# A change to a kernel

A Trainium2 kernel in Tile for eight cores. Each change is traced through the code before it is run; then its result is given, and at the end why.

## The inputs

From the reference program:

~~~python
kernel_name = 'mk_adaln_d1_jaxref_r8_165f82'
~~~

The reference program's inputs, by name, type and shape, before any split over the cores:

~~~text
L0_attn_x: bfloat16 [4, 1024, 128]
L0_attn_Wq: bfloat16 [6, 128, 128]
L0_attn_bq: bfloat16 [6, 128]
L0_attn_Wk: bfloat16 [6, 128, 128]
L0_attn_bk: bfloat16 [6, 128]
L0_attn_Wv: bfloat16 [6, 128, 128]
L0_attn_bv: bfloat16 [6, 128]
L0_attn_Wo: bfloat16 [6, 128, 128]
L0_attn_bo: bfloat16 [6, 128]
L0_attn_W1: bfloat16 [6, 128, 512]
L0_attn_b1: bfloat16 [6, 512]
L0_attn_W2: bfloat16 [6, 512, 128]
L0_attn_b2: bfloat16 [6, 128]
L0_attn_ln1_g: bfloat16 [6, 128]
L0_attn_ln1_b: bfloat16 [6, 128]
L0_attn_ln2_g: bfloat16 [6, 128]
L0_attn_ln2_b: bfloat16 [6, 128]
L0_attn_lnf_g: bfloat16 [128]
L0_attn_lnf_b: bfloat16 [128]
L0_ffn_w_gate: bfloat16 [16, 128]
L0_ffn_w1_e: bfloat16 [16, 64, 128]
L0_ffn_w3_e: bfloat16 [16, 64, 128]
L0_ffn_w2_e: bfloat16 [16, 128, 64]
L0_ffn_w1_s: bfloat16 [128, 128]
L0_ffn_w3_s: bfloat16 [128, 128]
L0_ffn_w2_s: bfloat16 [128, 128]
L0_c: bfloat16 [4, 128]
L0_wmod: bfloat16 [128, 768]
~~~

## The kernel

This version passes the check below. Parts that the changes do not touch are left out, as marked.

~~~python
import ml_dtypes
import numpy as np
import concourse.bass as bass
import concourse.tile as tile
from concourse import mybir
from concourse.replica_groups import (
    CoreAddress,
    get_dma_mask_from_physical,
    logical_to_physical_core_id,
)
BF = mybir.dt.bfloat16
F32 = mybir.dt.float32
AF = mybir.ActivationFunctionType
ALU = mybir.AluOpType
AX = mybir.AxisListType
bf16 = ml_dtypes.bfloat16
L, D, HID, NQ = 6, 128, 512, 512
SCALE = 1.0 / float(np.sqrt(8.0))
BLOB = {k: (128 * i, 128) for i, k in enumerate(("ident", "cen", "inv", "mk", "vtm"))}
BAT = 0
DEN_MAX, DEN_MIN = 1e18, 1e-18
SHIFT = 32
EXPSET = "natural_log_exp_and_others"
def input_shard_spec():
    return {}
def _pos_encoding(S, Dm):
    pos = np.arange(S)
    level = np.frexp((pos + 1).astype(np.float64))[1] - 1
    coord = (pos >> level) / 2.0 ** level
    div = np.exp(np.arange(0, Dm, 2, dtype=np.float64) * -(np.log(10000.0) / Dm))
    ang = pos[:, None].astype(np.float64) * div[None, :]
    pe = np.zeros((S, Dm), np.float32)
    pe[:, 0::2] = (np.sin(ang) * coord[:, None]).astype(np.float32)
    pe[:, 1::2] = (np.cos(ang) * coord[:, None]).astype(np.float32)
    return pe
# ... lines 36 to 46 left out
    col = np.arange(128)
    mq = np.zeros((2, 128, 512), np.float32)
    for hg in range(2):
# ... lines 50 to 87 left out
def _leaves(half):
    out = []
    for j in range(32):
        free = 5 - bin(j).count("1")
        out.append((j + 32 * half, 8 << free))
    out.sort(key=lambda t: -t[1])
    return out
# ... lines 95 to 108 left out
def _redo(tc, ins, out, dram, cp, sh):
    nc = tc.nc
    V = nc.vector
    with tc.sbuf_pool(name="rp", bufs=1) as rp, tc.sbuf_pool(name="rw", bufs=2) as rw, tc.psum_pool(name="rpa", bufs=1) as pa, tc.psum_pool(name="rpb", bufs=2) as pb:
        def load(src, shape, nm, eng=nc.sync):
            t = rw.tile(shape, src.dtype, name=f"ld_{nm}", bufs=1)
            eng.dma_start(out=t[:], in_=src)
            return t
        def load32(src, shape, nm):
            t = load(src, shape, nm)
            o = rp.tile(shape, F32, name=f"r_{nm}")
            V.tensor_copy(o[:], t[:])
            return o
        def sb(shape, nm, dt=F32):
            return rp.tile(shape, dt, name=f"s_{nm}")
# ... lines 124 to 132 left out
        def bank(shape, nm="b"):
            return pb.tile(shape, F32, name=nm)
        def norm(src, dst):
            mu = rw.tile([128, 4], F32, name="mu")
            V.tensor_reduce(mu[:, 0:1], src, axis=AX.X, op=ALU.add)
            V.tensor_scalar(mu[:, 0:1], mu[:, 0:1], 1.0 / 128, None, op0=ALU.mult)
            V.tensor_scalar(dst, src, mu[:, 0:1], None, op0=ALU.subtract)
            sq = rw.tile([128, 128], F32, name="nsq")
            V.tensor_tensor(sq[:], dst, dst, op=ALU.mult)
            V.tensor_reduce(mu[:, 1:2], sq[:], axis=AX.X, op=ALU.add)
            nc.scalar.activation(mu[:, 2:3], mu[:, 1:2], AF.Sqrt, scale=1.0 / 128, bias=eps[:])
            V.reciprocal(mu[:, 3:4], mu[:, 2:3])
            V.tensor_scalar(dst, dst, mu[:, 3:4], None, op0=ALU.mult)
        def tr(src, dst):
            p = bank([128, 128])
            nc.tensor.matmul(p[:], src, id32[:], start=True, stop=True)
            V.tensor_copy(dst, p[:])
        H = sb([128, 8, 128], "H")
        X = sb([128, 8, 128], "X")
        with tc.For_i(0, 4, 1) as b:
# ... lines 153 to 170 left out
            for v in (ga, gb):
                sg = rw.tile([128, 128], F32, name="sg")
                V.tensor_scalar(sg[:], v, 0.0, 2.0, op0=ALU.is_ge, op1=ALU.mult)
                V.tensor_scalar(sg[:], sg[:], -1.0, None, op0=ALU.add)
                ab = rw.tile([128, 128], F32, name="ab")
# ... lines 176 to 183 left out
            with tc.For_i(0, 6, 1) as l:
# ... lines 185 to 194 left out
                qT, kT = sb([128, 8, 128], "qT"), sb([128, 8, 128], "kT")
# ... lines 196 to 204 left out
                with tc.For_i(0, 8, 1) as qt:
# ... lines 206 to 211 left out
                    at = sb([128, 128], "at")
                    for hd in range(16):
                        qm = rw.tile([128, 128], F32, name="qm")
                        V.tensor_scalar(qm[:], q1[:], hm16[:, hd:hd + 1], None, op0=ALU.mult)
                        S = pa.tile([128, 8, 128], F32, name="S")
                        for k2 in range(2):
                            nc.tensor.matmul(S[:, 4 * k2:4 * k2 + 4, :], qm[:], kT[:, 4 * k2:4 * k2 + 4, :], start=True, stop=True)
                        Sm = rw.tile([128, 8, 128], F32, name="Sm")
                        V.tensor_tensor(Sm[:], S[:], sm[:], op=ALU.mult)
                        st = rw.tile([128, 4], F32, name="st")
# ... lines 222 to 226 left out
                        PT = pa.tile([128, 8, 128], F32, name="PT")
                        for t in range(8):
                            nc.tensor.matmul(PT[:, t, :], Sm[:, t, :], id32[:], start=True, stop=True)
                        Ps = rw.tile([128, 8, 128], F32, name="Ps")
# ... lines 231 to 249 left out
                    G = sb([128, 4, 128], "G")
# ... lines 251 to 259 left out
                    h2 = sb([128, 128], "h2")
# ... lines 261 to 263 left out
            with tc.For_i(0, 8, 1) as qt:
# ... lines 265 to 300 left out
                sm_ = sb([128, 1], "smm")
# ... lines 302 to 310 left out
                po = pa.tile([128, 128], F32, name="po")
                for k in range(9):
# ... lines 313 to 318 left out
                    sg = rw.tile([128, 128], F32, name="sgl")
                    nc.scalar.activation(sg[:], p[:, 0, :], AF.Silu)
                    a1 = rw.tile([128, 128], F32, name="a1")
                    V.tensor_tensor(a1[:], p[:, 1, :], sg[:], op=ALU.mult)
                    a2 = rw.tile([128, 128], BF, name="a2")
# ... lines 324 to 333 left out
def kernel(tc: tile.TileContext, ins: dict, outs: list) -> None:
    nc = tc.nc
    C = _consts()
# ... lines 337 to 339 left out
    with contextlib.ExitStack() as es:
        cp = es.enter_context(tc.sbuf_pool(name="cp", bufs=1))
        phase = es.enter_context(contextlib.ExitStack())
        kp = phase.enter_context(tc.sbuf_pool(name="kp", bufs=1))
        wp = phase.enter_context(tc.sbuf_pool(name="wp", bufs=2))
        w1p = phase.enter_context(tc.sbuf_pool(name="w1p", bufs=1))
        pp = phase.enter_context(tc.sbuf_pool(name="pp", bufs=4))
# ... lines 347 to 350 left out
        def psm(shape, w=None):
            if w is None:
                flip[0] ^= 1
                w = flip[0]
            return pm.tile(shape, F32, name=f"m{w}")
        def qpat(ap, j):
            v = ap.rearrange("p (a b c d e f) -> p a b c d e f", a=2, b=2, c=2, d=2, e=2, f=8)
            idx = [slice(None)]
            for bit in (4, 3, 2, 1, 0):
                idx.append(0 if (j >> bit) & 1 else slice(None))
            idx.append(slice(None))
            return v[tuple(idx)].opt()
        pid = nc.sync.partition_id()
        f = pid % 2
# ... lines 365 to 367 left out
        vecs = cp.tile([128, 128], BF, name="vecs")
        nc.vector.memset(vecs[:], 0.0)
        names = (("L0_attn_bq", 6), ("L0_attn_bk", 6), ("L0_attn_bv", 6), ("L0_attn_bo", 6),
                 ("L0_attn_b2", 6), ("L0_attn_ln1_g", 6), ("L0_attn_ln1_b", 6), ("L0_attn_ln2_g", 6),
                 ("L0_attn_ln2_b", 6), ("L0_attn_lnf_g", 1), ("L0_attn_lnf_b", 1))
        for nm, n in names:
            off[nm] = row
            row += n
        def load_vec(nm, n, eng):
            src = ins[nm]
            src = src[:].rearrange("(o d) -> o d", o=1) if nm.startswith("L0_attn_lnf") else src[:, :]
            eng.dma_start(out=vecs[off[nm]:off[nm] + n, :], in_=src)
        cb = cp.tile([128, C["blob"].shape[1]], BF, name="cblob")
        nc.scalar.dma_start(out=cb[:], in_=dram["blob"][:, :])
        wmod = cp.tile([128, 768], BF, name="wmod")
        nc.scalar.dma_start(out=wmod[:], in_=ins["L0_wmod"][:, :])
        cvec = cp.tile([1, 128], BF, name="cvec")
        nc.sync.dma_start(out=cvec[:], in_=ins["L0_c"][bass.ds(bat, 1), :])
        xn = cp.tile([128, 4, 128], BF, name="xn")
# ... lines 387 to 390 left out
        def load_f(k, shape):
            t = cp.tile(shape, npdt[k], name=f"c_{k}")
            nc.sync.dma_start(out=t[:], in_=dram[k][bass.ds(f, 1), :, :].rearrange("o p q -> p (o q)"))
            cst[k] = t
        W = {}
        for nm in ("Wq", "Wk", "Wv", "Wo"):
            W[nm] = cp.tile([128, 6, 128], BF, name=f"w_{nm}")
        nc.sync.dma_start(out=W["Wk"][:, 0, :], in_=ins["L0_attn_Wk"][0, :, :])
        for nm, n in names[:3]:
            load_vec(nm, n, nc.sync)
# ... lines 401 to 404 left out
        msk = cp.tile([128, 10], F32, name="msk")
        nc.sync.dma_start(out=msk[:], in_=dram["msk"][:, :])
        cst["rmask"], cst["cmask"] = msk[:, 0:8], msk[:, 8:10]
        mbr = kp.tile([128, 2, 256], BF, name="mbr")
        W1 = kp.tile([128, 6, 512], BF, name="W1")
        W2 = kp.tile([128, 24, 128], BF, name="W2")
        b1m = kp.tile([128, 6, 512], BF, name="b1m")
        wn = {nm: cp.tile([128, 9, 128], BF, name=f"n_{nm}") for nm in ("w1", "w3", "w2")}
        wg = cp.tile([16, 128], BF, name="wg")
        cst["cen32"] = cp.tile([128, 128], F32, name="c_cen32")
        cst["sel"] = cp.tile([16, 1024], BF, name="c_sel")
        def loads_layer(l, after=None):
            out = []
            def ld(dst, src):
                d = nc.sync.dma_start(out=dst, in_=src)
                if after is not None:
                    sync_after(d, after)
                out.append(d)
            if l == 0:
                ld(mbr[:], dram["mbar"][:, :])
            else:
                for nm in ("Wk", "Wq", "Wv"):
                    ld(W[nm][:, l, :], ins[f"L0_attn_{nm}"][l, :, :])
            ld(W["Wo"][:, l, :], ins["L0_attn_Wo"][l, :, :])
            ld(W1[:, l, :], ins["L0_attn_W1"][l, :, :])
            ld(W2[:, 4 * l:4 * l + 4, :], ins["L0_attn_W2"][l, :, :].rearrange("(c p) d -> p c d", p=128))
            if l == 0:
                for nm, n in names[3:]:
                    load_vec(nm, n, nc.sync)
                ld(b1m[0:1, :, :], ins["L0_attn_b1"][:, :].rearrange("(o l) d -> o l d", o=1))
            return out
        def loads_moe(after):
            def ld(dst, src):
                sync_after(nc.sync.dma_start(out=dst, in_=src), after)
            ld(cst["cen32"][:], dram["cen32"][:, :])
            ld(cst["sel"][:], dram["sel"][:, :])
            ld(wg[:], ins["L0_ffn_w_gate"][:, :])
            for nm in ("w1", "w3"):
                ld(wn[nm][:, 0:8, :], ins[f"L0_ffn_{nm}_e"][:, :, :].rearrange("(k e) f h -> (e f) k h", e=2))
                ld(wn[nm][:, 8, :], ins[f"L0_ffn_{nm}_s"][:, :])
            ld(wn["w2"][:, 0:8, :].rearrange("h k (e f) -> h k e f", e=2), ins["L0_ffn_w2_e"][:, :, :].rearrange("(k e) h f -> h k e f", e=2))
            ld(wn["w2"][:, 8, :], ins["L0_ffn_w2_s"][:, :])
        def nosync_after(ins, prev):
            tc.add_manual_dep(ins.ins, prev.ins.name, mybir.DependencyInfo(mybir.DependencyClass.NoSync, mybir.DependencyReason.DATA), reason="order")
        def sync_after(ins_, prev):
            tc.add_manual_dep(ins_.ins, prev.ins.name, mybir.DependencyInfo(mybir.DependencyClass.Sync, mybir.DependencyReason.DATA), reason="order")
        ident, cen, rmask, cmask, vtm, mk, mq, inv = (cst[k] for k in ("ident", "cen", "rmask", "cmask", "vtm", "mk", "mq", "inv"))
        Kbd = [kp.tile([128, 32, 8, 16], BF, name=f"Kbd{h}") for h in range(2)]
        Vst = [kp.tile([128, 32, 2, 128], BF, name=f"Vst{h}") for h in range(2)]
        Vn = [kp.tile([128, 2, 2, 128], BF, name=f"Vn{h}") for h in range(2)]
        nc.vector.memset(Vst[0][:, :, :, 0:64].rearrange("p j h c -> p (j h) c"), 0.0)
        nc.gpsimd.memset(b1m[:].rearrange("p l d -> p (l d)").bitcast(F32), 0.0)
        ones = cp.tile([128, 512], BF, name="ones")
        nc.gpsimd.memset(ones[:], 1.0)
        epsc = cp.tile([128, 1], F32, name="epsc")
        nc.vector.memset(epsc[:], 1e-5)
        tiny = cp.tile([128, 1], BF, name="tiny")
        nc.vector.memset(tiny[:], 2.0 ** -SHIFT)
        shc = cp.tile([128, 1], F32, name="shc")
        nc.vector.memset(shc[:], -SHIFT * float(np.log(2.0)))
        nc.scalar.preload_act_table_set(EXPSET)
        vc = cp.tile([128, 64], F32, name="vcol")
        vcb = cp.tile([128, 64], BF, name="vcolb")
        pv = psm([128, 128])
        pc = psm([128, 1])
        nc.tensor.matmul(pc[:], cvec[:], ident[0:1, 0:1], start=True, stop=True)
        def col(nm, i=0):
            return vc[:, off[nm] + i:off[nm] + i + 1]
        t1 = cp.tile([128, 1], F32, name="t1")
        nc.scalar.activation(t1[:], pc[:], AF.Exp, scale=-1.0)
        nc.vector.tensor_scalar(t1[:], t1[:], 1.0, None, op0=ALU.add)
        nc.vector.reciprocal(t1[:], t1[:])
        sc = cp.tile([128, 1], F32, name="sc")
        nc.vector.tensor_tensor(sc[:], t1[:], pc[:], op=ALU.mult)
        shl = cp.tile([128, 2], BF, name="shl")
# ... lines 480 to 484 left out
        mod = cp.tile([128, 6], F32, name="mod")
        nc.vector.tensor_reduce(mod[:], pmod[:], axis=AX.X, op=ALU.add)
        sa, sb_ = mod[:, 0:1], mod[:, 3:4]
        ca1 = cp.tile([128, 1], F32, name="ca1")
        last_mod = nc.vector.tensor_scalar(ca1[:], mod[:, 1:2], 1.0, None, op0=ALU.add)
        pesa = cst["pe"]
        def ln_rstd(rc, pvar, n):
            sq = wp.tile([128, 256], BF, name="sq")
            nc.scalar.activation(sq[:, 0:n], rc, AF.Square)
            nc.tensor.matmul(pvar, inv, sq[:, 0:n], start=True, stop=True, skip_group_check=True)
            ln = w1p.tile([128, 256], F32, name="lnv")
            nc.scalar.activation(ln[:, 0:n], pvar, AF.Ln, bias=epsc[:])
            rs = wp.tile([128, 256], F32, name="rstd")
            last = nc.scalar.activation(rs[:, 0:n], ln[:, 0:n], AF.Exp, scale=-0.5)
            return rs, last
        xT = cp.tile([128, 512], BF, name="xT")
        pt = psm([128, 512])
# ... lines 502 to 506 left out
        for hf in range(2):
            q = slice(256 * hf, 256 * hf + 256)
            prc = psm([128, 512])
            nc.tensor.matmul(prc[:, 0:256], cen, xT[:, q], start=True, stop=True, skip_group_check=True)
            rs, _ = ln_rstd(prc[:, 0:256], prc[:, 256:512], 256)
            h0 = w1p.tile([128, 256], F32, name="tmpy")
            nc.vector.scalar_tensor_tensor(h0[:], prc[:, 0:256], ca1[:], rs[:], op0=ALU.mult, op1=ALU.mult)
            t = wp.tile([128, 256], BF, name=f"hx{hf}")
            nc.vector.scalar_tensor_tensor(t[:], h0[:], sa, pesa[:, q], op0=ALU.add, op1=ALU.add)
            hx.append(t)
        nc.tensor.matmul(pv[:, 0:32], vecs[0:32, :], ident[0:32, 0:32], start=True, stop=True)
        nc.vector.tensor_copy(vc[:, 0:18], pv[:, 0:18])
        def late_mod():
            cb1 = cp.tile([128, 1], F32, name="cb1")
            nc.vector.tensor_scalar(cb1[:], mod[:, 4:5], 1.0, None, op0=ALU.add)
            gab = [cb1]
            for k, nm in ((2, "ga"), (5, "gb")):
                sg = cp.tile([128, 1], F32, name=f"sg{nm}")
                nc.vector.tensor_scalar(sg[:], mod[:, k:k + 1], 0.0, 2.0, op0=ALU.is_ge, op1=ALU.mult)
                nc.vector.tensor_scalar(sg[:], sg[:], -1.0, None, op0=ALU.add)
                ab = cp.tile([128, 1], F32, name=f"ab{nm}")
                nc.vector.tensor_scalar(ab[:], mod[:, k:k + 1], -1.0, 0.25, op0=ALU.mult, op1=ALU.max)
                nc.vector.tensor_tensor(ab[:], ab[:], mod[:, k:k + 1], op=ALU.max)
                g = cp.tile([128, 1], F32, name=f"g{nm}")
                nc.vector.tensor_tensor(g[:], ab[:], sg[:], op=ALU.mult)
                gab.append(g)
            return gab
        alpha, beta = cst["pe"][:, 512:513], cst["pe"][:, 513:514]
        alpha1 = cp.tile([128, 1], F32, name="alpha1")
        nc.vector.tensor_scalar(alpha1[:], alpha, 1.0, None, op0=ALU.add)
        alpha1 = alpha1[:]
        for h in range(2):
            if h:
                nosync_after(nc.vector.memset(Vst[1][:, :, :, 0:64].rearrange("p j h c -> p (j h) c"), 0.0), last_mod)
            nc.gpsimd.tensor_scalar(Vn[h][:, :, :, 64:128].rearrange("p t g x -> p (t g) x"), ones[:, 0:256].rearrange("p (a x) -> p a x", a=4), alpha1, None, op0=ALU.mult)
            (nc.gpsimd if h == 0 else nc.vector).tensor_copy(Vst[h][:, :, :, 64:128].rearrange("p j h c -> p (j h) c"), vtm[:, 64:128].unsqueeze(1).broadcast_to([128, 64, 64]))
        hrem = [[cp.tile([128, 256], BF, name=f"hrem{h}{i}") for i in range(2)] for h in range(2)]
        recv = cp.tile([128, 7, 514], BF, name="recv")
        okt = cp.tile([128, 2, 256], F32, name="okt")
        nc.gpsimd.memset(okt[:], 1.0)
        Wvp = cp.tile([128, 6, 4, 2, 16], BF, name="Wvp")
        Wva = cp.tile([128, 6, 128], BF, name="Wva")
        hsum = cp.tile([128, 4], F32, name="hsum")
        hsb = cp.tile([128, 2], BF, name="hsb")
        vsA = cp.tile([128, 2], F32, name="vsA")
        vsB = cp.tile([128, 2], F32, name="vsB")
# ... lines 553 to 555 left out
        bqkv = cp.tile([128, 3, 6], F32, name="bqkv")
        bkm = cp.tile([128, 6, 8], F32, name="bkm")
        Woc = cp.tile([128, 6, 128], BF, name="Woc")
        cb2 = cp.tile([128, 6, 2], F32, name="cb2")
        cv = cp.tile([128, 13, 128], BF, name="cv")
        bvb = cp.tile([128, 6], BF, name="bvb")
        def vb(nm, i):
            return vcb[:, off[nm] + i:off[nm] + i + 1]
        def late_vectors():
            pv = psm([128, 128])
            nc.tensor.matmul(pv[:, 0:64], vecs[0:64, :], ident[0:64, 0:64], start=True, stop=True)
            nc.vector.tensor_copy(vc[:, 18:56], pv[:, 18:56])
            nc.vector.tensor_copy(vcb[:, 0:56], vc[:, 0:56])
        def prep_weights(l, early):
            if early:
                for hg in range(2):
                    nc.gpsimd.tensor_copy(Wvp[:, l, :, hg, :], W["Wv"][:, l, 64 * hg:64 * hg + 64].rearrange("p (g x) -> p g x", g=4))
                nc.gpsimd.tensor_scalar(Wva[:, l, :], W["Wv"][:, l, :], alpha, None, op0=ALU.mult)
                src = vc[:, off["L0_attn_bq"]:off["L0_attn_bq"] + 18].rearrange("p (k l) -> p k l", k=3)[:, :, l:l + 1]
                if l:
                    pb = psm([128, 4])
                    b = vb("L0_attn_ln2_b", l - 1)
                    for k, nm in enumerate(("Wq", "Wk", "Wv")):
                        nc.tensor.matmul(pb[:, k:k + 1], W[nm][:, l, :], b, start=True, stop=True, skip_group_check=True)
                    nc.vector.tensor_tensor(bqkv[:, :, l:l + 1], src, pb[:, 0:3].unsqueeze(2), op=ALU.add)
                else:
                    nc.vector.tensor_copy(bqkv[:, :, l:l + 1], src)
                nc.vector.tensor_scalar(bkm[:, l, :], rmask, bqkv[:, 1, l:l + 1], None, op0=ALU.mult)
                return
            nc.vector.tensor_copy(bvb[:, l:l + 1], bqkv[:, 2, l:l + 1])
            pbo = psm([128, 4])
            nc.tensor.matmul(pbo[:, 0:1], W["Wo"][:, l, :], bvb[:, l:l + 1], start=True, stop=True)
            nc.vector.tensor_tensor(cb2[:, l, 0:1], pbo[:, 0:1], col("L0_attn_bo", l), op=ALU.add)
            if l:
                nc.vector.tensor_tensor(cb2[:, l, 0:1], cb2[:, l, 0:1], col("L0_attn_ln2_b", l - 1), op=ALU.add)
            nc.vector.tensor_tensor(cb2[:, l, 1:2], col("L0_attn_b2", l), col("L0_attn_ln1_b", l), op=ALU.add)
            rsum = wp.tile([128, 5], F32, name="rsum")
            nosync_after(nc.vector.tensor_copy(rsum[:, 0:1], epsc[:]), marks[(l, 1)])
            nc.vector.tensor_reduce(rsum[:, 4:5], W["Wo"][:, l, :], axis=AX.X, op=ALU.add)
            nc.vector.tensor_reduce(rsum[:, 0:4], W2[:, 4 * l:4 * l + 4, :], axis=AX.X, op=ALU.add)
            nc.vector.tensor_scalar(rsum[:], rsum[:], 1.0 / 128, None, op0=ALU.mult)
            nc.gpsimd.tensor_scalar(cv[:, 2 * l, :], cen, cb2[:, l, 0:1], None, op0=ALU.mult)
            nc.gpsimd.tensor_tensor(Woc[:, l, :], W["Wo"][:, l, :], rsum[:, 4:5].broadcast_to([128, 128]), op=ALU.subtract)
            nc.gpsimd.tensor_scalar(cv[:, 2 * l + 1, :], cen, cb2[:, l, 1:2], None, op0=ALU.mult)
            nc.gpsimd.tensor_tensor(W2[:, 4 * l:4 * l + 4, :], W2[:, 4 * l:4 * l + 4, :], rsum[:, 0:4].unsqueeze(2).broadcast_to([128, 4, 128]), op=ALU.subtract)
            pb1 = psm([128, 512])
            nc.tensor.matmul(pb1[0:1, :], vb("L0_attn_ln1_b", l), W1[:, l, :], start=True, stop=True)
            nc.vector.tensor_tensor(b1m[0:1, l, :], pb1[0:1, :], b1m[0:1, l, :], op=ALU.add)
            if l == L - 1:
                nc.gpsimd.tensor_scalar(cv[:, 12, :], cen, col("L0_attn_ln2_b", 5), None, op0=ALU.mult)
        def ln_out(pr, g, out):
            rs, last = ln_rstd(pr[:, 0:256], pr[:, 256:512], 256)
            nc.vector.scalar_tensor_tensor(out, pr[:, 0:256], g, rs[:, 0:256], op0=ALU.mult, op1=ALU.mult)
            return last
        def exchange(src, dst):
            with tc.collective(replica_groups=[list(range(8))], sems=1, shared_outs=[dst[:]], entry=tile.Entry(first=tile.TO_THE_HBM_SIBLING, own="first")) as cc:
                n = None
                for arm in tc.SwitchCoreId([mybir.EngineType.Pool], n=128):
                    me = logical_to_physical_core_id(arm.logical, 0)
                    to = logical_to_physical_core_id(arm.logical ^ 1, 0)
                    peer = CoreAddress.from_physical(to)
                    mask = get_dma_mask_from_physical(me, to)
                    n = mask.bit_count()
                    cc.remote_dma(dst[:], src[:], remote_sem=cc.sems[0], pid=peer.pnc, routing_id=peer.rid, dma_engine_mask=mask)
                return cc.wait_inc(cc.sems[0], n, acquire=[dst[:]], expected_ns=1500)
        qTs = {}
        marks = {}
        kmm = [None]
        act_after, last_exp = [None], [None]
        def prep(l, hf):
            own, rem = hx[hf], hrem[hf][l % 2]
            kb, vs, vn = Kbd[hf], Vst[hf], Vn[hf]
            exchange(own, rem)
            wv = Wvp[:, l, :, :, :].rearrange("p g h x -> p (g h x)")
            bk = bqkv[:, 1, l:l + 1]
            kT = wp.tile([128, 32, 2, 8], BF, name="kT")
            vt = wp.tile([128, 32, 2, 8], BF, name="vt")
            qT = wp.tile([128, 256], BF, name=f"qT{hf}")
            qTs[hf] = qT
            pk = psm([128, 512], hf)
            km = nc.tensor.matmul(pk[:, 0:256], W["Wk"][:, l, :], own[:], start=True, stop=True, skip_group_check=True)
            if hf == 0:
                kmm[0] = km
            nc.scalar.activation(kT[:, :, 0, :], pk[:, 0:256].rearrange("p (j k) -> p j k", k=8), AF.Identity, bias=bk)
            pq = pn.tile([128, 2, 256], F32, name=f"nd{hf}")
            nc.tensor.matmul(pq[:, 0, :], W["Wq"][:, l, :], own[:], start=True, stop=True, skip_group_check=True)
            nc.tensor.matmul(pq[:, 1, :], wv, own[:], start=True, stop=True, skip_group_check=True)
            nc.scalar.activation(qT[:], pq[:, 0, :], AF.Identity, bias=bqkv[:, 0, l:l + 1])
            nc.scalar.activation(vt[:, :, 0, :], pq[:, 1, :].rearrange("p (j k) -> p j k", k=8), AF.Copy)
            nc.tensor.matmul(pk[:, 256:512], W["Wk"][:, l, :], rem[:], start=True, stop=True, skip_group_check=True)
            nc.vector.tensor_scalar(kT[:, :, 1, :], pk[:, 256:512].rearrange("p (j k) -> p j k", k=8), bk, None, op0=ALU.add)
            kflat = kT[:].rearrange("p j s k -> p j (s k)")
            lk = la = None
            for a in range(8):
                if a >= 6:
                    la = nc.scalar.activation(kb[:, :, a, :].rearrange("p j (s k) -> p s j k", s=2), pk[:].rearrange("p (s j k) -> p s j k", s=2, k=8),
                                         AF.Identity, bias=bkm[:, l, a:a + 1], scale=rmask[:, a:a + 1])
                else:
                    lk = nc.vector.tensor_scalar(kb[:, :, a, :], kflat, rmask[:, a:a + 1], None, op0=ALU.mult)
            pv = psm([128, 512], hf)
            nc.tensor.matmul(pv[:, 0:256], wv, rem[:], start=True, stop=True, skip_group_check=True)
            nc.scalar.activation(vt[:, :, 1, :], pv[:, 0:256].rearrange("p (j k) -> p j k", k=8), AF.Copy)
            vx = wp.tile([128, 32, 32], BF, name="vx")
            vin = vt[:].rearrange("p j s k -> p j (s k)").unsqueeze(2).broadcast_to([128, 32, 2, 16])
            tr = nc.vector.transpose(vx[:].rearrange("p j (c k) -> p j c k", c=2), vin)
            nosync_after(tr, lk)
            marks[(l, hf)] = tr
            for g in range(4):
                for a2 in range(2):
                    a = 2 * g + a2
                    src = vx[32 * g:32 * g + 32, :, :].rearrange("p j (hg a d) -> p j hg a d", hg=2, a=2)[:, :, :, a2, :]
                    nc.vector.tensor_scalar(vs[32 * g:32 * g + 32, :, :, 8 * a:8 * a + 8], src, cmask[32 * g:32 * g + 32, a2:a2 + 1], None, op0=ALU.mult)
            pn_ = pn.tile([128, 2, 256], F32, name=f"nd{hf}")
            for t in range(2):
                o = pn_[:, 0, 128 * t:128 * t + 128]
                nc.tensor.matmul(o, own[:, 128 * t:128 * (t + 1)], Wva[:, l, :], start=True, stop=False, skip_group_check=True)
                nc.tensor.matmul(o, rem[:, 128 * t:128 * (t + 1)], W["Wv"][:, l, :], start=False, stop=True, skip_group_check=True)
            vcopy = nc.vector.tensor_copy(vn[:, :, :, 0:64], pn_[:, 0, :].rearrange("p (t g x) -> p t g x", g=2, t=2))
            nosync_after(vcopy, tr)
            nc.vector.tensor_reduce(hsum[:, 2 * hf:2 * hf + 1], own[:], axis=AX.X, op=ALU.add)
            if hf:
                nc.vector.tensor_reduce(hsum[:, 3:4], rem[:], axis=AX.X, op=ALU.add)
        nds = {}
        def umul(l, qh, kh, first):
            if first:
                nds[qh] = pn.tile([128, 2, 256], F32, name=f"nd{qh}")
            nd = nds[qh]
            vn = Vn[kh]
            for c in range(2):
                for hg in range(2):
                    nc.tensor.matmul(nd[:, hg, :], vn[:, c, hg, :], mbr[:, c, :], start=(first and c == 0 and hg == 0), stop=False, skip_group_check=True)
        def ucst(l):
            t = wp.tile([128, 2], F32, name="hst")
            nc.vector.tensor_tensor(t[:, 0:1], hsum[:, 0:1], hsum[:, 2:3], op=ALU.add)
            nc.vector.tensor_scalar(hsb[:, 0:1], t[:, 0:1], beta, None, op0=ALU.mult)
            nc.vector.tensor_tensor(t[:, 1:2], hsum[:, 2:3], hsum[:, 3:4], op=ALU.add)
            nc.vector.tensor_scalar(t[:, 1:2], t[:, 1:2], 2.0 ** -SHIFT, None, op0=ALU.mult)
            nc.vector.scalar_tensor_tensor(hsb[:, 1:2], hsum[:, 0:1], beta, t[:, 1:2], op0=ALU.mult, op1=ALU.add)
            pu = psm([64, 4], 1)
            for hg in range(2):
                nc.tensor.matmul(pu[:, 2 * hg:2 * hg + 2], W["Wv"][:, l, 64 * hg:64 * hg + 64], hsb[:], start=True, stop=True, skip_group_check=True)
            pv2 = pu[:].rearrange("p (g q) -> p g q", g=2)
            nc.vector.tensor_copy(vsA[0:64, :], pv2[:, :, 0])
            nc.vector.tensor_copy(vsB[0:64, :], pv2[:, :, 1])
        def scores(i, kh, qh, ch):
            kb, qT = Kbd[kh], qTs[qh]
            n = sum(x[1] for x in ch)
            S = ps.tile([128, 2, 512], F32, name="S")
            for hg in range(2):
                r = slice(64 * hg, 64 * hg + 64)
                mm = nc.tensor.matmul(S[:, hg, 0:n], mk[r, :], mq[r, 0:n], start=True, stop=False, skip_group_check=True)
                nosync_after(mm, kmm[0])
            o = 0
            for k, (j, m) in enumerate(ch):
                for hg in range(2):
                    r = slice(64 * hg, 64 * hg + 64)
                    nc.tensor.matmul(S[:, hg, o:o + m], kb[r, j, :, :].rearrange("p a k -> p (a k)"), qpat(qT[r, :], j), start=False, stop=False, skip_group_check=True)
                o += m
            P = pp.tile([128, 2, 512], BF, name="P")
            e = nc.scalar.activation(P[:, :, 0:n], S[:, :, 0:n], AF.Exp, scale=SCALE, bias=shc[:])
            if act_after[0] is not None:
                nosync_after(e, act_after[0])
            last_exp[0] = e
            return P
        def av(kh, qh, ch, P):
            nd, vs = nds[qh], Vst[kh]
            for hg in range(2):
                o = 0
                for (j, n) in ch:
                    nc.tensor.matmul(qpat(nd[:, hg, :], j), vs[:, j, hg, :], P[:, hg, o:o + n], start=False, stop=False, skip_group_check=True)
                    o += n
        def post1(l, hf, after=None):
            nd = nds[hf]
            atT = wp.tile([128, 256], BF, name="atT")
            lnd = w1p.tile([128, 2, 256], F32, name="lnd")
            rd = w1p.tile([128, 2, 256], F32, name="rd")
            for hg in range(2):
                ln0 = nc.scalar.activation(lnd[64:128, hg, :], nd[64:128, hg, :], AF.Ln, bias=vs_[hf][64:128, hg:hg + 1])
                if after is not None:
                    nosync_after(ln0, after)
            for hg in range(2):
                nc.scalar.activation(rd[64:128, hg, :], lnd[64:128, hg, :], AF.Exp, scale=-1.0)
                nc.vector.scalar_tensor_tensor(atT[64 * hg:64 * hg + 64, :], nd[0:64, hg, :], vs_[hf][0:64, hg:hg + 1], rd[64:128, hg, :], op0=ALU.add, op1=ALU.mult)
            den = nd[64:128, :, :]
            nc.vector.scalar_tensor_tensor(okt[64:128, :, :], den, DEN_MAX, okt[64:128, :, :], op0=ALU.is_le, op1=ALU.mult)
            if hf == 0:
                nc.vector.scalar_tensor_tensor(okt[64:128, :, 0:1], den[:, :, 0:1], DEN_MIN, okt[64:128, :, 0:1], op0=ALU.is_ge, op1=ALU.mult)
            pr = psm([128, 512], hf)
            nc.tensor.matmul(pr[:, 0:256], cen, hx[hf][:], start=True, stop=False, skip_group_check=True)
            nc.tensor.matmul(pr[:, 0:256], cv[:, 2 * l, :], ones[:, 0:256], start=False, stop=False, skip_group_check=True)
            nc.tensor.matmul(pr[:, 0:256], Woc[:, l, :], atT[:], start=False, stop=True, skip_group_check=True)
            h1 = wp.tile([128, 256], BF, name=f"h1{hf}")
            last = ln_out(pr, col("L0_attn_ln1_g", l), h1[:])
            return h1, last
        def ffn1(l, h1):
            F = ps.tile([128, 2, 512], F32, name="S")
            for c in range(4):
                o = F[:, c // 2, 256 * (c % 2):256 * (c % 2) + 256]
                nc.tensor.matmul(o, b1m[:, l, 128 * c:128 * (c + 1)], ones[:, 0:256], start=(c % 2 == 0), stop=False, skip_group_check=True)
            for c in range(4):
                o = F[:, c // 2, 256 * (c % 2):256 * (c % 2) + 256]
                nc.tensor.matmul(o, W1[:, l, 128 * c:128 * (c + 1)], h1[:], start=False, stop=True, skip_group_check=True)
            return F
        def gelu(F):
            G = wp.tile([128, 2, 512], BF, name="gelu")
            return G, nc.scalar.activation(G[:], F[:], AF.Gelu)
        def post2(l, hf, h1, G):
            pr = psm([128, 512], hf)
            nc.tensor.matmul(pr[:, 0:256], cen, h1[:], start=True, stop=False, skip_group_check=True)
            nc.tensor.matmul(pr[:, 0:256], cv[:, 2 * l + 1, :], ones[:, 0:256], start=False, stop=False, skip_group_check=True)
            for c in range(4):
                nc.tensor.matmul(pr[:, 0:256], W2[:, 4 * l + c, :], G[:, c // 2, 256 * (c % 2):256 * (c % 2) + 256], start=False, stop=(c == 3), skip_group_check=True)
            h2 = wp.tile([128, 256], BF, name=f"hx{hf}")
            last = ln_out(pr, col("L0_attn_ln2_g", l), h2[:])
            hx[hf] = h2
            return last
        prep_weights(0, True)
        prep(0, 0)
        loads_layer(0)
        CH = _chunks(0)
        gab = []
        laterB = lambda: prep(0, 1)
        for l in range(L):
            work = [(0, 0, c) for c in CH] + [(0, 1, c) for c in CH] + [(1, 0, c) for c in CH[::-1]]
            pend = []
            for i, w in enumerate(work):
# ... lines 782 to 784 left out
                if i == 2:
# ... lines 786 to 788 left out
                    if l + 1 < L:
                        loads_layer(l + 1, marks[(l, 1)])
                    else:
                        loads_moe(marks[(l, 1)])
                    umul(l, 0, 0, True)
                if i == 5:
                    prep_weights(l, False)
                    if l + 1 < L:
                        prep_weights(l + 1, True)
                    umul(l, 1, 0, True)
                if i == 10:
                    ucst(l)
                    hB, l1B = post1(l, 1)
                if i == 9:
                    umul(l, 0, 1, False)
                if len(pend) > 2:
                    av(*pend.pop(0))
            while pend:
                av(*pend.pop(0))
            hA, lastA = post1(l, 0)
            FB = ffn1(l, hB)
            FA = ffn1(l, hA)
            GB, gB = gelu(FB)
            nosync_after(gB, lastA)
            GA, gA = gelu(FA)
            nosync_after(gA, gB)
            pre = nc.scalar.preload_act_table_set(EXPSET)
            nosync_after(pre, gA)
            post2(l, 0, hA, GA)
            if l + 1 < L:
                prep(l + 1, 0)
                def laterB(l=l, hB=hB, GB=GB):
                    post2(l, 1, hB, GB)
                    prep(l + 1, 1)
            else:
                post2(l, 1, hB, GB)
        cb1, ga, gb = gab
        nc.gpsimd.memset(recv[:].rearrange("p r d -> p (r d)").bitcast(F32), 0.0)
        wT = {}
        for nm in ("w1", "w3", "w2"):
            wT[nm] = cp.tile([128, 9, 128], BF, name=f"t_{nm}")
# ... lines 830 to 837 left out
        wgT = cp.tile([128, 16], F32, name="wgT")
        nc.vector.tensor_copy(wgT[:], pg[:])
        Aa = cp.tile([128, 1], F32, name="Aa")
        nc.vector.tensor_tensor(Aa[:], ga[:], col("L0_attn_lnf_g"), op=ALU.mult)
        Ab = cp.tile([128, 1], F32, name="Ab")
        nc.vector.tensor_tensor(Ab[:], ga[:], col("L0_attn_lnf_b"), op=ALU.mult)
        x2 = cp.tile([128, 512], F32, name="x2")
        hm = cp.tile([128, 512], F32, name="hm")
        hmb = cp.tile([128, 512], BF, name="hmb")
        for hf in range(2):
            q = slice(256 * hf, 256 * hf + 256)
            pr = psm([128, 512])
            nc.tensor.matmul(pr[:, 0:256], cen, hx[hf][:], start=True, stop=False, skip_group_check=True)
            nc.tensor.matmul(pr[:, 0:256], cv[:, 12, :], ones[:, 0:256], start=False, stop=True, skip_group_check=True)
            y = w1p.tile([128, 256], F32, name="tmpy")
            ln_out(pr, Aa[:], y[:])
            nc.vector.scalar_tensor_tensor(x2[:, q], y[:], Ab[:], xT[:, q], op0=ALU.add, op1=ALU.add)
            pr = psm([128, 512])
            nc.tensor.matmul(pr[:, 0:256], cst["cen32"][:], x2[:, q], start=True, stop=True, skip_group_check=True)
            y = w1p.tile([128, 256], F32, name="tmpy")
            ln_out(pr, cb1[:], y[:])
            nc.vector.tensor_scalar(hm[:, q], y[:], sb_, None, op0=ALU.add)
            nc.vector.tensor_copy(hmb[:, q], hm[:, q])
# ... lines 861 to 863 left out
        s = cp.tile([128, 4, 4, 4], F32, name="gs")
        sf = s[:].rearrange("p t g e -> p (t g e)")
        nc.scalar.activation(sf, pg[:].rearrange("p t e -> p (t e)"), AF.Exp, scale=-1.0)
        nc.vector.tensor_scalar(sf, sf, 1.0, None, op0=ALU.add)
        nc.vector.reciprocal(sf, sf)
        def top2(v, n, nm, cp=cp):
            mx = cp.tile([128, n, 2], F32, name=f"mx{nm}")
            mn = cp.tile([128, n, 2], F32, name=f"mn{nm}")
# ... lines 872 to 874 left out
            top = cp.tile([128, n], F32, name=f"top{nm}")
            sec = cp.tile([128, n], F32, name=f"sec{nm}")
# ... lines 877 to 879 left out
            nc.vector.tensor_tensor(sec[:], sec[:], mn[:, :, 0], op=ALU.max)
            return top, sec
        t1_, t2_ = top2(s[:].rearrange("p t g e -> p (t g) e"), 16, "a")
        gsc = cp.tile([128, 4, 4], F32, name="gsc")
        nc.vector.tensor_tensor(gsc[:].rearrange("p t g -> p (t g)"), t1_[:], t2_[:], op=ALU.add)
        _, gth = top2(gsc[:], 4, "b")
        al = cp.tile([128, 4, 4], F32, name="al")
        nc.vector.tensor_tensor(al[:], gsc[:], gth[:].unsqueeze(2).broadcast_to([128, 4, 4]), op=ALU.is_ge)
        ms = cp.tile([128, 4, 16], F32, name="ms")
        nc.vector.tensor_tensor(ms[:].rearrange("p t (g e) -> p (t g) e", g=4), s[:].rearrange("p t g e -> p (t g) e"),
                                al[:].rearrange("p t g -> p (t g)").unsqueeze(2).broadcast_to([128, 16, 4]), op=ALU.mult)
        t8 = cp.tile([128, 4, 8], F32, name="t8")
        for t in range(4):
            nc.vector.max(t8[:, t, :], ms[:, t, :])
        se = cp.tile([128, 4, 16], F32, name="se")
        nc.vector.tensor_tensor(se[:], ms[:], t8[:, :, 3:4].broadcast_to([128, 4, 16]), op=ALU.is_ge)
        nc.vector.tensor_tensor(se[:], se[:], ms[:], op=ALU.mult)
        sm = cp.tile([128, 4], F32, name="sm")
# ... lines 898 to 900 left out
        cmb = cp.tile([128, 4, 16], BF, name="cmb")
# ... lines 902 to 905 left out
        ct = cp.tile([16, 512], BF, name="ct")
        nc.vector.tensor_copy(ct[:], pct[:])
        po = pn.tile([128, 512], F32, name="nd0")
        sel = cst["sel"]
        for k in range(9):
            S = ps.tile([128, 2, 512], F32, name="S")
            nc.tensor.matmul(S[:, 0, :], wT["w1"][:, k, :], hmb[:], start=True, stop=True)
            nc.tensor.matmul(S[:, 1, :], wT["w3"][:, k, :], hmb[:], start=True, stop=True)
            sg = w1p.tile([128, 512], BF, name="sgl")
            nc.scalar.activation(sg[:], S[:, 0, :], AF.Silu)
            a1 = wp.tile([128, 512], BF, name="a1")
            nc.vector.tensor_tensor(a1[:], S[:, 1, :], sg[:], op=ALU.mult)
            if k < 8:
                pcb = psm([128, 512])
                nc.tensor.matmul(pcb[:], sel[:, 128 * k:128 * (k + 1)], ct[:], start=True, stop=True)
                a2 = wp.tile([128, 512], BF, name="a2")
                nc.vector.tensor_tensor(a2[:], pcb[:], a1[:], op=ALU.mult)
            else:
                a2 = a1
            nc.tensor.matmul(po[:], wT["w2"][:, k, :], a2[:], start=(k == 0), stop=(k == 8))
        oT = cp.tile([128, 512], BF, name="oT")
# ... lines 927 to 930 left out
        on = cp.tile([128, 514], BF, name="on")
        okm = cp.tile([128, 1], F32, name="okm")
# ... lines 933 to 936 left out
        rows = out[:, :, :].rearrange("b (f t p) d -> (b f) p t d", f=2, p=128)
        with tc.collective(replica_groups=[list(range(8))], sems=1, shared_outs=[recv[:]]) as cc:
            for arm in tc.SwitchCoreId([mybir.EngineType.Pool], n=128):
                rank = arm.logical % 8
                base = arm.logical - rank
                me = logical_to_physical_core_id(arm.logical, 0)
                if rank == 0:
                    tot = 0
                    for r in range(1, 8):
                        tot += get_dma_mask_from_physical(logical_to_physical_core_id(base + r, 0), me).bit_count()
                    cc.wait_entry_barrier(synchronizes=[recv[:]])
                    cc.wait_inc(cc.sems[0], tot, acquire=[recv[:]])
                else:
                    to = logical_to_physical_core_id(base, 0)
                    peer = CoreAddress.from_physical(to)
                    cc.remote_dma(recv[:, rank - 1, :], on[:], remote_sem=cc.sems[0], pid=peer.pnc, routing_id=peer.rid,
                                  dma_engine_mask=get_dma_mask_from_physical(me, to))
        nc.sync.dma_start(out=rows[0], in_=on[:, 0:512].rearrange("p (t d) -> p t d", d=128))
        for r in range(1, 8):
            eng = nc.sync if r % 2 else nc.scalar
            eng.dma_start(out=rows[r], in_=recv[:, r - 1, 0:512].rearrange("p (t d) -> p t d", d=128))
        fl = cp.tile([128, 1], F32, name="fl")
        nc.vector.tensor_reduce(fl[:], recv[:, :, 512:513].rearrange("p r o -> p (r o)"), axis=AX.X, op=ALU.max)
        nc.vector.tensor_tensor(fl[:], fl[:], on[:, 512:513], op=ALU.add)
        flb = cp.tile([128, 1], BF, name="flb")
# ... lines 962 to 964 left out
        fli = cp.tile([1, 1], mybir.dt.int32, name="fli")
# ... lines 966 to 971 left out
~~~

## The check

Each version is built for the chip and then run in the instruction-level simulator with its race detector on. The run must end, and the outputs must be finite and agree with the reference within bounds. A version can fail by a data race, a semaphore race, a deadlock, NaN or inf, wrong values, a read of memory that it has not written, or a refusal by the build. The simulator fills memory that was never written with NaN and refuses most reads of bytes that still belong to an earlier tile. Tile gives a tile its slot at its first write; tiles of one tag take their slots in the order in which the code first writes them, while other ready work may be reordered; a deadlock over slots is found when the kernel is built.

## Change 1, to the kernel above

~~~diff
--- before.py
+++ after.py
@@ -488,9 +488,12 @@
         ca1 = cp.tile([128, 1], F32, name="ca1")
         last_mod = nc.vector.tensor_scalar(ca1[:], mod[:, 1:2], 1.0, None, op0=ALU.add)
         pesa = cst["pe"]
-        def ln_rstd(rc, pvar, n):
+        def ln_rstd(rc, pvar, n, dve=False):
             sq = wp.tile([128, 256], BF, name="sq")
-            nc.scalar.activation(sq[:, 0:n], rc, AF.Square)
+            if dve:
+                nc.vector.tensor_tensor(sq[:, 0:n], rc, rc, op=ALU.mult)
+            else:
+                nc.scalar.activation(sq[:, 0:n], rc, AF.Square)
             nc.tensor.matmul(pvar, inv, sq[:, 0:n], start=True, stop=True, skip_group_check=True)
             ln = w1p.tile([128, 256], F32, name="lnv")
             nc.scalar.activation(ln[:, 0:n], pvar, AF.Ln, bias=epsc[:])
@@ -599,12 +602,13 @@
             nc.gpsimd.tensor_scalar(cv[:, 2 * l + 1, :], cen, cb2[:, l, 1:2], None, op0=ALU.mult)
             nc.gpsimd.tensor_tensor(W2[:, 4 * l:4 * l + 4, :], W2[:, 4 * l:4 * l + 4, :], rsum[:, 0:4].unsqueeze(2).broadcast_to([128, 4, 128]), op=ALU.subtract)
             pb1 = psm([128, 512])
-            nc.tensor.matmul(pb1[0:1, :], vb("L0_attn_ln1_b", l), W1[:, l, :], start=True, stop=True)
+            mm = nc.tensor.matmul(pb1[0:1, :], vb("L0_attn_ln1_b", l), W1[:, l, :], start=True, stop=True)
+            nosync_after(mm, smm[0])
             nc.vector.tensor_tensor(b1m[0:1, l, :], pb1[0:1, :], b1m[0:1, l, :], op=ALU.add)
             if l == L - 1:
                 nc.gpsimd.tensor_scalar(cv[:, 12, :], cen, col("L0_attn_ln2_b", 5), None, op0=ALU.mult)
-        def ln_out(pr, g, out):
-            rs, last = ln_rstd(pr[:, 0:256], pr[:, 256:512], 256)
+        def ln_out(pr, g, out, dve=False):
+            rs, last = ln_rstd(pr[:, 0:256], pr[:, 256:512], 256, dve)
             nc.vector.scalar_tensor_tensor(out, pr[:, 0:256], g, rs[:, 0:256], op0=ALU.mult, op1=ALU.mult)
             return last
         def exchange(src, dst):
@@ -617,10 +621,10 @@
                     mask = get_dma_mask_from_physical(me, to)
                     n = mask.bit_count()
                     cc.remote_dma(dst[:], src[:], remote_sem=cc.sems[0], pid=peer.pnc, routing_id=peer.rid, dma_engine_mask=mask)
-                return cc.wait_inc(cc.sems[0], n, acquire=[dst[:]], expected_ns=1500)
+                return cc.wait_inc(cc.sems[0], n, acquire=[dst[:]], expected_ns=900)
         qTs = {}
         marks = {}
-        kmm = [None]
+        kmm, smm = [None], [None]
         act_after, last_exp = [None], [None]
         def prep(l, hf):
             own, rem = hx[hf], hrem[hf][l % 2]
@@ -628,32 +632,36 @@
             exchange(own, rem)
             wv = Wvp[:, l, :, :, :].rearrange("p g h x -> p (g h x)")
             bk = bqkv[:, 1, l:l + 1]
-            kT = wp.tile([128, 32, 2, 8], BF, name="kT")
+            kT = wp.tile([128, 2, 32, 8], BF, name="kT")
             vt = wp.tile([128, 32, 2, 8], BF, name="vt")
             qT = wp.tile([128, 256], BF, name=f"qT{hf}")
             qTs[hf] = qT
             pk = psm([128, 512], hf)
-            km = nc.tensor.matmul(pk[:, 0:256], W["Wk"][:, l, :], own[:], start=True, stop=True, skip_group_check=True)
-            if hf == 0:
-                kmm[0] = km
-            nc.scalar.activation(kT[:, :, 0, :], pk[:, 0:256].rearrange("p (j k) -> p j k", k=8), AF.Identity, bias=bk)
+            nc.tensor.matmul(pk[:, 0:256], W["Wk"][:, l, :], own[:], start=True, stop=True, skip_group_check=True)
+            nc.scalar.activation(kT[:, 0, :, :], pk[:, 0:256].rearrange("p (j k) -> p j k", k=8), AF.Identity, bias=bk)
             pq = pn.tile([128, 2, 256], F32, name=f"nd{hf}")
             nc.tensor.matmul(pq[:, 0, :], W["Wq"][:, l, :], own[:], start=True, stop=True, skip_group_check=True)
             nc.tensor.matmul(pq[:, 1, :], wv, own[:], start=True, stop=True, skip_group_check=True)
             nc.scalar.activation(qT[:], pq[:, 0, :], AF.Identity, bias=bqkv[:, 0, l:l + 1])
             nc.scalar.activation(vt[:, :, 0, :], pq[:, 1, :].rearrange("p (j k) -> p j k", k=8), AF.Copy)
-            nc.tensor.matmul(pk[:, 256:512], W["Wk"][:, l, :], rem[:], start=True, stop=True, skip_group_check=True)
-            nc.vector.tensor_scalar(kT[:, :, 1, :], pk[:, 256:512].rearrange("p (j k) -> p j k", k=8), bk, None, op0=ALU.add)
-            kflat = kT[:].rearrange("p j s k -> p j (s k)")
-            lk = la = None
+            lk = None
+            def bd(s, a, act):
+                o = kb[:, :, a, 8 * s:8 * s + 8]
+                if act:
+                    return nc.scalar.activation(o, pk[:, 256 * s:256 * s + 256].rearrange("p (j k) -> p j k", k=8), AF.Identity, bias=bkm[:, l, a:a + 1], scale=rmask[:, a:a + 1])
+                return nc.vector.tensor_scalar(o, kT[:, s, :, :], rmask[:, a:a + 1], None, op0=ALU.mult)
             for a in range(8):
-                if a >= 6:
-                    la = nc.scalar.activation(kb[:, :, a, :].rearrange("p j (s k) -> p s j k", s=2), pk[:].rearrange("p (s j k) -> p s j k", s=2, k=8),
-                                         AF.Identity, bias=bkm[:, l, a:a + 1], scale=rmask[:, a:a + 1])
-                else:
-                    lk = nc.vector.tensor_scalar(kb[:, :, a, :], kflat, rmask[:, a:a + 1], None, op0=ALU.mult)
+                bd(0, a, False)
+            km = nc.tensor.matmul(pk[:, 256:512], W["Wk"][:, l, :], rem[:], start=True, stop=True, skip_group_check=True)
+            if hf == 0:
+                kmm[0] = km
+            nc.vector.tensor_scalar(kT[:, 1, :, :], pk[:, 256:512].rearrange("p (j k) -> p j k", k=8), bk, None, op0=ALU.add)
+            for a in range(8):
+                r = bd(1, a, a >= 5)
+                if a < 5:
+                    lk = r
             pv = psm([128, 512], hf)
-            nc.tensor.matmul(pv[:, 0:256], wv, rem[:], start=True, stop=True, skip_group_check=True)
+            vrm = nc.tensor.matmul(pv[:, 0:256], wv, rem[:], start=True, stop=True, skip_group_check=True)
             nc.scalar.activation(vt[:, :, 1, :], pv[:, 0:256].rearrange("p (j k) -> p j k", k=8), AF.Copy)
             vx = wp.tile([128, 32, 32], BF, name="vx")
             vin = vt[:].rearrange("p j s k -> p j (s k)").unsqueeze(2).broadcast_to([128, 32, 2, 16])
@@ -668,7 +676,8 @@
             pn_ = pn.tile([128, 2, 256], F32, name=f"nd{hf}")
             for t in range(2):
                 o = pn_[:, 0, 128 * t:128 * t + 128]
-                nc.tensor.matmul(o, own[:, 128 * t:128 * (t + 1)], Wva[:, l, :], start=True, stop=False, skip_group_check=True)
+                vmm = nc.tensor.matmul(o, own[:, 128 * t:128 * (t + 1)], Wva[:, l, :], start=True, stop=False, skip_group_check=True)
+                nosync_after(vmm, vrm)
                 nc.tensor.matmul(o, rem[:, 128 * t:128 * (t + 1)], W["Wv"][:, l, :], start=False, stop=True, skip_group_check=True)
             vcopy = nc.vector.tensor_copy(vn[:, :, :, 0:64], pn_[:, 0, :].rearrange("p (t g x) -> p t g x", g=2, t=2))
             nosync_after(vcopy, tr)
@@ -709,7 +718,7 @@
             for k, (j, m) in enumerate(ch):
                 for hg in range(2):
                     r = slice(64 * hg, 64 * hg + 64)
-                    nc.tensor.matmul(S[:, hg, o:o + m], kb[r, j, :, :].rearrange("p a k -> p (a k)"), qpat(qT[r, :], j), start=False, stop=False, skip_group_check=True)
+                    smm[0] = nc.tensor.matmul(S[:, hg, o:o + m], kb[r, j, :, :].rearrange("p a k -> p (a k)"), qpat(qT[r, :], j), start=False, stop=False, skip_group_check=True)
                 o += m
             P = pp.tile([128, 2, 512], BF, name="P")
             e = nc.scalar.activation(P[:, :, 0:n], S[:, :, 0:n], AF.Exp, scale=SCALE, bias=shc[:])
@@ -766,7 +775,7 @@
             for c in range(4):
                 nc.tensor.matmul(pr[:, 0:256], W2[:, 4 * l + c, :], G[:, c // 2, 256 * (c % 2):256 * (c % 2) + 256], start=False, stop=(c == 3), skip_group_check=True)
             h2 = wp.tile([128, 256], BF, name=f"hx{hf}")
-            last = ln_out(pr, col("L0_attn_ln2_g", l), h2[:])
+            last = ln_out(pr, col("L0_attn_ln2_g", l), h2[:], True)
             hx[hf] = h2
             return last
         prep_weights(0, True)
@@ -798,11 +807,12 @@
                     umul(l, 1, 0, True)
                 if i == 10:
                     ucst(l)
-                    hB, l1B = post1(l, 1)
                 if i == 9:
                     umul(l, 0, 1, False)
                 if len(pend) > 2:
                     av(*pend.pop(0))
+                if i == 11:
+                    hB, l1B = post1(l, 1)
             while pend:
                 av(*pend.pop(0))
             hA, lastA = post1(l, 0)
~~~

### Trace

1. The hunks, in order.
 - `ln_rstd` gains `dve`. When it is set, `sq` (SBUF, tag sq) is written by `nc.vector.tensor_tensor(sq[:, 0:n], rc, rc, op=ALU.mult)`.
 - In `prep_weights`, the `pb1` matmul gets a NoSync edge from `smm[0]`.
 - `ln_out` passes `dve` on.
 - In `exchange`, `expected_ns` goes from 1500 to 900.
 - The list `smm` is new.
 - In `prep`, `kT` becomes [128, 2, 32, 8]. The `Kbd` fill is split by source s through `bd`, and `km` is now the `rem` matmul. `vrm` is named.
 - `vmm` gets an edge from `vrm`.
 - `scores` stores `smm[0]`.
 - `post2` calls `ln_out(..., True)`.
 - `post1(l, 1)` moves from i == 10 to the end of i == 11.

2. `kT` layout: is every element of `kb` still written with the right value? `kb` is [128, 32, 8, 16]. For s=0, a=0, the output is `kb[:, :, 0, 0:8]`, shape [128, 32, 8], and the input `kT[:, 0, :, :]` is also [128, 32, 8]. For s=1, a=4, the DVE writes `kb[:, :, 4, 8:16]` from `kT[:, 1, :, :]`. For s=1, a=7, ScalarE reads `pk[:, 256:512]` viewed as [128, 32, 8], with scale `rmask` and bias `bkm[:, l, 7:8]`. `bkm` is `rmask` times `bqkv[:, 1]`, so rmask·pk + rmask·bk equals rmask·(pk + bk). Over s in {0, 1} and a in 0..7, all sixteen 8-wide blocks are filled. `kT[:, 0]` comes from the Identity activation and `kT[:, 1]` from the DVE add, each written before its readers. The values agree with the old ones.

3. Does the second matmul into `pk` harm the first half? Both halves are 256 fp32, together one 2 KiB bank. `start=True` on columns 256:512 clears written-bits over the bank, not data, as the Trainium skill's PSUM page states. Nothing accumulates on columns 0:256 afterwards. PE, ACT and DVE accesses to that bank belong to one tile, and Tile orders same-bank pairs of two engines, so no bank conflict arises.

4. `lk` now ends as the a=4 instruction of s=1. It is always set before `nosync_after(tr, lk)`, and both run on the Vector engine. The edge points backwards in program order.

5. Can `kmm` now close a cycle? `scores` puts its mask matmul after `km`, which needs `rem` from the exchange. The scores with `kh` = 0 need `kb`, whose s=1 half needs that matmul anyway. The sibling sends its `own` before needing this core's scores. `km` for layer l+1 is traced after all scores of layer l and before those of l+1. The edge is backwards and closes no cycle.

6. `nosync_after(mm, smm[0])` runs in `prep_weights(l, False)` at i == 5. Is `smm[0]` still None there? The lines issuing `scores` (782 to 784) are left out, but `pend` holds work from earlier trips and `umul(l, 1, 0, True)` at i == 5 precedes the B-query avs. Trips 0 to 4 must have traced scores, so it is set. The scores wait for S slots, freed by Exp, and Exp does not read `pb1` or `b1m`. `b1m` is read only in `ffn1`, later. No cycle.

7. `vmm` after `vrm`: `vrm` writes `pv` of tag m{hf}, whose slot comes free once `pk` has been read. The last of those readers need `rem`, and the matmul following `vmm` also needs `rem`. `pn_` waits for `pq` as before. The order equals program order, so it closes.

8. Is i == 11 reached, and is `nds[1]` complete? `work` has 3·len(CH) entries. The printed old code needed i == 10, so at least 12 exist. By `_leaves`, columns total 8·243 = 1944, which at 512 a chunk fits four chunks (`_chunks` is left out). With four, B queries are items 4 to 7. With `len(pend) > 2` and one append a trip, trip i pops item i-2, so item 7 is consumed at i = 9. `post1(l, 1)` at the end of i = 11 follows it, and also follows `ucst(l)`, which writes `vsA` and `vsB`. `hB` is defined before `ffn1(l, hB)`. The move is sound.

9. `expected_ns` is named as a time expectation; the increment count `n` and the semaphore are unchanged.

10. The squared operand: is `tensor_tensor(sq, rc, rc)` legal? In `post2`, `pr = psm([128, 512], hf)` and `psm` returns `pm.tile(shape, F32, ...)`, a pool whose tiles are matmul outputs, so PSUM. `ln_out` passes `pr[:, 0:256]` as `rc`. Both `in0` and `in1` therefore lie in PSUM. The Trainium skill's PSUM page says a VectorE instruction may take at most one tensor input from PSUM; given two, the second is read as zeros with no error on the chip. A pointer scalar is exempt, but neither operand is [P, 1]. That both name the same bytes is no listed exemption. The other printed VectorE two-input operations on matmul results pair one PSUM operand with SBUF, for example `prc` with `rs`, `nd` with `rd`, `pcb` with `a1`.

11. What follows from it: `post2(0, 0, ...)` is the first call, reached on every core. If the builder checks the rule, the build stops there. If it is modelled as on the chip, `sq` is 0, the variance is 0, and `rstd` is 1/sqrt(1e-5), about 316 instead of the true value. `h2` would then be wrongly scaled in all six layers and both halves, driving scores far off. If neither checks nor models it, the product is right, since ScalarE's Square gave the same fp32 square rounded to bf16.

12. Weighing: the layout change, the edges and the moved `post1` close by steps 2 to 8. The double PSUM read breaks a stated operand rule on every schedule and is met first, when the instruction is built. Refusal is the likeliest form, wrong values the second. Some chance remains that the check does not enforce the rule. The forecast is a refusal by the build.

Verdict before the run: the build refuses it (chance of passing: 30 in 100).

### Result

The version was refused by the build.

~~~text
AssertionError: tensor_tensor: in0 and in1 cannot both be in PSUM; an instruction reads at most one non-scalar input from PSUM (copy one to SBUF first)
~~~

## Trying a fix

Step 10 found it: the message's `in0` and `in1` are both `rc`, the matmul result `pr[:, 0:256]` that `post2` passes with `True`. One factor must come from SBUF; the `rstd` tile, idle until `Exp`, can hold an fp32 copy inside the `dve` branch.

~~~diff
--- before.py
+++ after.py
@@ -491,6 +491,8 @@
         def ln_rstd(rc, pvar, n, dve=False):
             sq = wp.tile([128, 256], BF, name="sq")
+            rs = wp.tile([128, 256], F32, name="rstd")
             if dve:
-                nc.vector.tensor_tensor(sq[:, 0:n], rc, rc, op=ALU.mult)
+                nc.vector.tensor_copy(rs[:, 0:n], rc)
+                nc.vector.tensor_tensor(sq[:, 0:n], rc, rs[:, 0:n], op=ALU.mult)
             else:
                 nc.scalar.activation(sq[:, 0:n], rc, AF.Square)
@@ -498,5 +500,4 @@
             ln = w1p.tile([128, 256], F32, name="lnv")
             nc.scalar.activation(ln[:, 0:n], pvar, AF.Ln, bias=epsc[:])
-            rs = wp.tile([128, 256], F32, name="rstd")
             last = nc.scalar.activation(rs[:, 0:n], ln[:, 0:n], AF.Exp, scale=-0.5)
             return rs, last
~~~

The product now reads one operand from PSUM and an fp32 copy from SBUF, so values match the old square. No tile is added, so SBUF use is unchanged. `rstd` takes its slot earlier in `post2`, but with two buffers it waits only for an earlier call's reader, and `Exp` overwrites it after the product has read it. What remains is a second fault the build had not reached, in the moved `post1` or the new edges; that risk is modest. Chance of passing: 84 in 100.

The patched version passed the check.

The pass confirms that one PSUM operand and one SBUF copy satisfy the build, and that the rest of the change passes with them; it was not run on a chip. The patch cures the fault and keeps the square on VectorE. It gives up the single-instruction square: a copy is added, and the `rstd` slot is taken earlier in the `dve` branch. The new edges and the moved `post1` were not tested alone.

## Why change 1 failed

The rule that decides the case is VectorE's operand limit: at most one tensor input from PSUM, as the Trainium skill's PSUM page states; only pointer scalars and the `MATCH_VALUE_LOAD` pairs are exempt. Before the change, `ln_rstd` squared `rc` with `nc.scalar.activation(sq[:, 0:n], rc, AF.Square)`, which has a single tensor input, so the limit was never touched.

On a chip. The build refuses this version, so no program exists and nothing reaches a chip.

The trace in hindsight. The forecast of the trace was right. Step 10 decided it, by following `rc` back through `psm` to PSUM; step 11 names `post2(0, 0, ...)` as the first call.

Steps 6 and 8 rested on left-out lines: the calls to `scores`, one append to `pend` per trip, and four chunks from `_chunks`. Step 7 assumed how the slots of `pm` come free. Step 6 was wrong that `b1m` is read only in `ffn1`: `nc.vector.tensor_tensor(b1m[0:1, l, :], pb1[0:1, :], b1m[0:1, l, :], op=ALU.add)` reads it as well. That read comes after the matmul that has the new edge and no scores traced before it depend on it, so the edge still closes no cycle.

The result settles that the build enforces the operand rule, which step 12 left open. The patched version keeps the square on VectorE, the new `kT` layout, the edges from `smm` and `vrm`, and the later `post1(l, 1)`, so the check accepts them together. No second fault showed.

To carry over. For each VectorE operation with two tensor inputs, follow both to their pools: at most one may lie in PSUM. A tile multiplied by itself counts twice, so a Square of a PSUM tile cannot be moved from ScalarE to VectorE as a `tensor_tensor` of that tile with itself.
